# Block top-k token selection, gated retention, and top-two mixture-of-experts feed-forward

A Trainium2 kernel in raw Bass, and a series of changes to it. Each change is traced through the code, then its result is given.

The sync engine streams `x` through `xring`, the vector engine scores the tokens and picks 16 of each 128-token block, and the pool engine gathers them into `hsel`: 32 tiles, handled as 8 groups of 4. `mix_schedule` interleaves `first` (normalisation and the Q, K, V and gate products) of one group with `second` (retention, output projection, residual, router logits) of the group before it. In the expert loop the tensor engine's `up` and `lower` alternate with a Gelu on the scalar engine, and `lower` leaves each expert's product in `down[e % 2]`, a view of a `pscore` bank. The vector engine adds it, scaled by `conf`, into `acc`, normalises the sum, adds `hsel` to it in one of the two halves of `yo`, and the sync engine stores that half. All order between engines, and much of the order within the vector engine, comes from semaphore counts written out by hand.

## The inputs

The reference program's inputs, by name, type and shape:

~~~text
x: float32 [128, 256, 128]
L0_tok_W: float32 [1, 128]
L0_tok_b: float32 [1]
L0_attn_W_Q: float32 [128, 128]
L0_attn_W_K: float32 [128, 128]
L0_attn_W_V: float32 [128, 128]
L0_attn_W_G: float32 [128, 128]
L0_attn_W_O: float32 [128, 128]
L0_attn_gn_weight: float32 [128]
L0_attn_gn_bias: float32 [128]
L0_ffn_Wg: float32 [128, 8]
L0_ffn_W1: float32 [8, 128, 512]
L0_ffn_b1: float32 [8, 512]
L0_ffn_W2: float32 [8, 512, 128]
L0_ffn_b2: float32 [8, 128]
L0_ffn_ln_g: float32 [128]
L0_ffn_ln_b: float32 [128]
L0_ffn_out_g: float32 [128]
L0_ffn_out_b: float32 [128]
~~~

## The kernel

This version passes the check below.

~~~python
from contextlib import ExitStack
import numpy as np
import concourse.bass as bass
from concourse import mybir
ALU = mybir.AluOpType
ACT = mybir.ActivationFunctionType
F32 = mybir.dt.float32
BF16 = mybir.dt.bfloat16
U32 = mybir.dt.uint32
AX_X = mybir.AxisListType.X
P = 128
B, S, D = 128, 256, 128
BLOCK, TOPK = 128, 16
ROWS = B * S // BLOCK
HALVES = ROWS // P
T = S // BLOCK * TOPK
TILES = B * T // P
GT = 4
GN = GT * P
G = TILES // GT
HEADS, DH = 8, 16
E, HID = 8, 512
HC = HID // P
EPS = 1e-5
LOWEST = -3.4028234663852886e38
CH = 16
NCH = BLOCK // CH
RING = 4
C_MASK, C_ID = 0, HEADS * P
C_PAR = C_ID + P
C_ROW8 = C_PAR + 2
C_ROW16 = C_ROW8 + 8
C_BASE = C_ROW16 + 16
C_IOTA = C_BASE + 1
C_HALF = C_IOTA + E
C_ALL = C_HALF + 4
def constants():
    c = np.zeros((P, C_ALL), np.float32)
    p = np.arange(P)
    s, t = p[:, None], p[None, :]
    seen = (s // T == t // T) & (t >= s)
    for h in range(HEADS):
        gamma = 1.0 - 2.0 ** (-5.0 - h)
        c[:, C_MASK + h * P:C_MASK + (h + 1) * P] = np.where(seen, gamma ** np.maximum(t - s, 0), 0.0)
    c[:, C_ID:C_ID + P] = np.eye(P)
    c[:, C_PAR] = DH ** -0.5 * (p // DH % 2 == 0)
    c[:, C_PAR + 1] = DH ** -0.5 * (p // DH % 2 == 1)
    c[:, C_ROW8:C_ROW8 + 8] = p[:, None] % 8 == np.arange(8)
    c[:, C_ROW16:C_ROW16 + 16] = p[:, None] // 8 == np.arange(16)
    c[:, C_BASE] = BLOCK * p
    c[:, C_IOTA:C_IOTA + E] = np.arange(E)
    c[:, C_HALF:C_HALF + 4] = -0.5
    return c
ds = bass.ds
SMALL = 14
def program(nc, x, tok_w, tok_b, wq, wk, wv, wg, wo, gn_w, gn_b, ffn_wg, w1, b1, w2, b2,
            ln_g, ln_b, out_g, out_b, consts, out):
    x_chunks = x.rearrange("b (k c t) d -> (b k) c (t d)", c=NCH, t=CH)
    x_tokens = x.rearrange("b s d -> (b s) d")
    out_groups = out.rearrange("b t d -> (b t) d").rearrange("(g j p) d -> g p j d", j=GT, p=P)
    with ExitStack() as ctx:
        def sb(name, shape, dt=F32):
            return ctx.enter_context(nc.sbuf_tensor(name, shape, dt))
        def ps(name, shape):
            return ctx.enter_context(nc.psum_tensor(name, shape, F32))
        def sem(name):
            return ctx.enter_context(nc.semaphore(name))
        cst = sb("cst", [P, C_ALL])
        decay = cst[:, C_MASK:C_MASK + HEADS * P].rearrange("p (j n) -> p j n", j=4)
        ident = cst[:, C_ID:C_ID + P]
        tokw = sb("tokw", [P, D])
        tokb = sb("tokb", [P, 1])
        wq_s, wk_s, wo_s = sb("wq_s", [P, D]), sb("wk_s", [P, D]), sb("wo_s", [P, D])
        wvg = sb("wvg", [P, 2, D])
        vmean = sb("vmean", [P, HEADS])
        gnw, gnb = sb("gnw", [P, D]), sb("gnb", [P, D])
        outg, outb = sb("outg", [P, D]), sb("outb", [P, D])
        lng, lnb = sb("lng", [P, 1]), sb("lnb", [P, 1])
        wgate = sb("wgate", [P, E])
        w1_s = sb("w1_s", [P, E, HID])
        w2_s = sb("w2_s", [P, E, HC, D])
        b1_s = sb("b1_s", [P, E * HC])
        b1_rows = sb("b1_rows", [E * HC, P])
        xring = sb("xring", [P, RING, CH * D])
        product = sb("product", [P, D])
        score = sb("score", [P, BLOCK])
        score2 = sb("score2", [P, BLOCK])
        best = sb("best", [P, TOPK])
        besti = sb("besti", [P, TOPK], U32)
        bestf = sb("bestf", [P, TOPK])
        spread = sb("spread", [P, 8, TOPK])
        index = sb("index", [P, TILES], U32)
        hsel = sb("hsel", [P, TILES, D])
        stats = sb("stats", [P, 2, GT, 6])
        meanvar = sb("meanvar", [P, GT, 2])
        meanvar2 = sb("meanvar2", [P, GT, 2])
        var1 = sb("var1", [P, GT])
        rstd1 = sb("rstd1", [P, GT])
        ln = sb("ln", [P, GT, D])
        lnT = sb("lnT", [P, GN])
        qeo = sb("qeo", [P, 2, GT, 2, P])
        kT = sb("kT", [P, 2, GN])
        vg = sb("vg", [P, 2, GT, 2, D])
        prob = sb("prob", [P, GT, HEADS, P])
        square = sb("square", [P, GN])
        gvar = sb("gvar", [P, GT * HEADS])
        gvar2 = sb("gvar2", [P, GT * HEADS])
        grstd = sb("grstd", [P, GT * HEADS])
        halves = sb("halves", [P, GT * HEADS])
        gate = sb("gate", [P, GT, D])
        normed = sb("normed", [P, GT, D])
        normw = sb("normw", [P, GT, D])
        pre = sb("pre", [P, GT, D])
        th = sb("th", [P, GT, D])
        act_s = sb("act_s", [P, GT, D])
        actT = sb("actT", [P, GN])
        var2, rstd2 = sb("var2", [P, GT]), sb("rstd2", [P, GT])
        var3, rstd3 = sb("var3", [P, GT]), sb("rstd3", [P, GT])
        var4, rstd4 = sb("var4", [P, GT]), sb("rstd4", [P, GT])
        xnTg = sb("xnTg", [P, GN])
        topg, topig = sb("topg", [P, GT, 8]), sb("topig", [P, GT, 8], U32)
        hn2 = sb("hn2", [P, TILES, D])
        xhat = sb("xhat", [P, GT, D])
        xnT = sb("xnT", [P, G, GN])
        logit = sb("logit", [P, GT, E])
        top12 = sb("top12", [P, TILES, 2])
        topif = sb("topif", [P, TILES, 2])
        gap = sb("gap", [P, TILES])
        e2 = sb("e2", [P, TILES])
        esum = sb("esum", [P, TILES])
        conf12 = sb("conf12", [P, TILES, 2])
        pick1, pick2 = sb("pick1", [P, TILES, E]), sb("pick2", [P, TILES, E])
        conf = sb("conf", [P, TILES, E])
        hid = xring[:, :, :].rearrange("p a b -> p (a b)")[:, 0:2 * HC * GN].rearrange("p (a c n) -> p a c n", a=2, c=HC)
        b2hi, b2mid, b2lo = sb("b2hi", [1, E, D], BF16), sb("b2mid", [1, E, D], BF16), sb("b2lo", [1, E, D], BF16)
        b2rest, b2rest2, b2_s = (hn2[0:1, n * E:(n + 1) * E, :] for n in range(3))
        b2_parts = sb("b2_parts", [3, E, D], BF16)
        ones3 = sb("ones3", [3, P], BF16)
        acc, y, yw = ln, act_s, xhat
        yo = sb("yo", [P, 2, GT, D])
        meanvar3 = sb("meanvar3", [P, GT, 2])
        stats3 = sb("stats3", [P, GT, 6])
        bank = [ps(f"bank{i}", [P, 512]) for i in range(4)]
        pscore = ps("pscore", [P, 4, 2, 2 * P])
        ps_t1, ps_a, ps_b, ps_o = bank
        ps_t2, ps_wo, ps_t3, ps_r = (pscore[:, i].rearrange("p a b -> p (a b)") for i in range(4))
        s_cst, s_x0, s_w = sem("s_cst"), sem("s_tokw"), sem("s_weights")
        s_x = [sem(f"s_xchunk{i}") for i in range(RING)]
        s_score = sem("s_score")
        s_top = sem("s_top")
        s_spread = sem("s_spread")
        s_idxps = sem("s_idxps")
        s_index = sem("s_index")
        s_gather = [sem("s_gather0"), sem("s_gather1")]
        s_prep, s_v = sem("s_prep"), sem("s_v")
        s_b1t, s_b1 = sem("s_b1t"), sem("s_b1")
        s_stat1, s_rs1, s_ln = sem("s_stat1"), sem("s_rs1"), sem("s_ln")
        s_pow = sem("s_pow")
        s_t1, s_lnT = sem("s_t1"), sem("s_lnT")
        s_q, s_k, s_vg = sem("s_q"), sem("s_k"), sem("s_vg")
        s_qc, s_kc, s_vgc = sem("s_qc"), sem("s_kc"), sem("s_vgc")
        s_sc, s_prob, s_o = sem("s_sc"), sem("s_prob"), sem("s_o")
        s_sq, s_gvar, s_grs = sem("s_sq"), sem("s_gvar"), sem("s_grs")
        s_gate, s_norm, s_normw, s_pre = sem("s_gate"), sem("s_norm"), sem("s_normw"), sem("s_pre")
        s_th, s_act, s_t2, s_actT = sem("s_th"), sem("s_act"), sem("s_t2"), sem("s_actT")
        s_wo, s_h2, s_stat2, s_rs2, s_xhat = sem("s_wo"), sem("s_h2"), sem("s_stat2"), sem("s_rs2"), sem("s_xhat")
        s_t3, s_xnT, s_r, s_logit = sem("s_t3"), sem("s_xnT"), sem("s_r"), sem("s_logit")
        s_rt = sem("s_router")
        s_e2 = sem("s_e2")
        s_conft, s_confT = sem("s_conft"), sem("s_confT")
        s_up, s_hid, s_down, s_acc = sem("s_up"), sem("s_hid"), sem("s_down"), sem("s_acc")
        s_b2 = sem("s_b2")
        s_y, s_stat3, s_rs3, s_fin = sem("s_y"), sem("s_stat3"), sem("s_rs3"), sem("s_fin")
        s_out = [sem("s_out0"), sem("s_out1")]
        s_half, s_pf, s_ps, s_p3, s_xnTc = sem("s_half"), sem("s_pf"), sem("s_ps"), sem("s_p3"), sem("s_xnTc")
        s_df, s_ds, s_d3, s_hn2 = sem("s_df"), sem("s_ds"), sem("s_d3"), sem("s_hn2")
        s_mx, s_mi, s_tc, s_parts = sem("s_mx"), sem("s_mi"), sem("s_tc"), sem("s_parts")
        s_wbig = sem("s_wbig")
        down = [pscore[:, i].rearrange("p a b -> p (a b)") for i in range(2)]
        block = ctx.enter_context(nc.Block())
        def mix_schedule(eng, first, second):
            first(0, 0)
            first(1, 1)
            second(0, 0)
            with eng.Fori(0, (G - 2) // 2) as i:
                for odd in range(2):
                    g = i * 2 + (1 + odd)
                    first(g + 1, odd)
                    second(g, 1 - odd)
            second(G - 1, (G - 1) % 2)
        @block.sync
        def _(sp):
            sp.dma_start(tokw[:, :], tok_w[0].partition_broadcast(P)).then_inc(s_x0, 16)
            sp.dma_start(tokb[:, :], tok_b.partition_broadcast(P)).then_inc(s_x0, 16)
            for c in range(HALVES * NCH):
                half, k = c // NCH, c % NCH
                if c >= RING:
                    sp.wait_ge(s_score, c - RING + 1)
                sp.dma_start(xring[:, c % RING, :], x_chunks[half * P:(half + 1) * P, k, :]).then_inc(s_x[c % RING], 16)
                if c == 3:
                    sp.dma_start(cst[:, :], consts).then_inc(s_cst, 16)
            sp.wait_ge(s_v, 6)
            for n, part in enumerate((b2hi, b2mid, b2lo)):
                sp.dma_start(b2_parts[n:n + 1, :, :], part[:, :, :]).then_inc(s_parts, 16)
            for e in range(E):
                sp.dma_start(w1_s[:, e, :], w1[e]).then_inc(s_wbig, 16)
                sp.dma_start(w2_s[:, e, :, :], w2[e].rearrange("(c p) d -> p c d", p=P)).then_inc(s_wbig, 16)
            with sp.Fori(0, G // 2) as i:
                for odd in range(2):
                    g = i * 2 + odd
                    sp.wait_ge(s_fin, (g + 1) * (GT + 3))
                    sp.dma_start(out_groups[g], yo[:, odd, :, :]).then_inc(s_out[odd], 16)
            for odd in range(2):
                sp.wait_ge(s_out[odd], 16 * (G // 2) + 1)
        @block.gpsimd
        def _(pool):
            nc.gpsimd.memset(halves[:, :], -0.5).then_inc(s_half, 1)
            pool.wait_ge(s_half, 1)
            def power(dst, base):
                return nc.gpsimd.tensor_tensor(dst, base, halves[:, 0:base.shape[1]], ALU.pow)
            def gather(g):
                if g % (G // HALVES) == 0:
                    pool.wait_ge(s_index, g // (G // HALVES) + 1)
                if g >= 2:
                    pool.wait_ge(s_gather[g % 2], 16 * GT * (g // 2))
                for t in range(g * GT, (g + 1) * GT):
                    nc.gpsimd.indirect_dma_start(
                        out=hsel[:, t, :], out_offset=None, in_=x_tokens,
                        in_offset=bass.IndirectOffsetOnAxis(ap=index[:, t:t + 1], axis=0)).then_inc(s_gather[g % 2], 16)
            def first(g, par):
                pool.wait_ge(s_stat1, g + 1)
                power(rstd1[:, :], var1[:, :]).then_inc(s_rs1, 1)
            def second(g, par):
                pool.wait_ge(s_vgc, g * 2 + 2)
                nc.gpsimd.tensor_tensor(gate[:, :, :], vg[:, par, :, 1, :],
                                        gnb[:, :].unsqueeze(1).to_broadcast([P, GT, D]), ALU.add).then_inc(s_gate, 1)
                pool.wait_ge(s_gvar, g + 1)
                power(grstd[:, :], gvar2[:, :]).then_inc(s_grs, 1)
                pool.wait_ge(s_norm, g + 1)
                nc.gpsimd.tensor_tensor(normw[:, :, :], normed[:, :, :],
                                        gnw[:, :].unsqueeze(1).to_broadcast([P, GT, D]), ALU.mult).then_inc(s_normw, 1)
                pool.wait_ge(s_normw, g + 1)
                pool.wait_ge(s_gate, g + 1)
                nc.gpsimd.tensor_tensor(pre[:, :, :], normw[:, :, :], gate[:, :, :], ALU.add).then_inc(s_pre, 1)
                pool.wait_ge(s_stat2, g * 2 + 2)
                power(rstd2[:, :], var2[:, :]).then_inc(s_rs2, 1)
                power(rstd3[:, :], var3[:, :]).then_inc(s_rs2, 1)
                pool.wait_ge(s_xnT, g + 1)
                nc.gpsimd.tensor_copy(xnT[:, ds(g, 1), :], xnTg[:, :].unsqueeze(1)).then_inc(s_xnTc, 1)
            for g in range(G):
                gather(g)
            mix_schedule(pool, first, second)
            with pool.Fori(0, G) as g:
                pool.wait_ge(s_stat3, g + 1)
                power(rstd4[:, :], var4[:, :]).then_inc(s_rs3, 1)
        @block.scalar
        def _(act):
            small = [(wq_s[:, :], wq), (wk_s[:, :], wk), (wo_s[:, :], wo), (wvg[:, 0, :], wv), (wvg[:, 1, :], wg), (wgate[:, :], ffn_wg),
                     (gnw[:, :], gn_w.partition_broadcast(P)), (gnb[:, :], gn_b.partition_broadcast(P)),
                     (outg[:, :], out_g.partition_broadcast(P)), (outb[:, :], out_b.partition_broadcast(P)),
                     (lng[:, :], ln_g.unsqueeze(1)), (lnb[:, :], ln_b.unsqueeze(1)),
                     (b1_rows[:, :], b1.rearrange("e (c p) -> (e c) p", p=P)), (b2_s[:, :, :], b2.unsqueeze(0))]
            assert len(small) == SMALL
            for dst, src in small:
                act.dma_start(dst, src).then_inc(s_w, 16)
            def first(g, par):
                act.wait_ge(s_t1, g + 1)
                nc.scalar.activation(lnT[:, :], ps_t1[:, :], ACT.Copy).then_inc(s_lnT, 1)
                act.wait_ge(s_q, g + 1)
                for odd in range(2):
                    nc.scalar.activation(qeo[:, par, :, odd, :], ps_a[:, :].rearrange("p (t n) -> p t n", t=GT), ACT.Copy,
                                         scale=cst[:, C_PAR + odd:C_PAR + odd + 1]).then_inc(s_qc, 1)
                act.wait_ge(s_k, g + 1)
                nc.scalar.activation(kT[:, par, :], ps_b[:, :], ACT.Copy).then_inc(s_kc, 1)
                for r, bank_ in enumerate((ps_a, ps_b)):
                    act.wait_ge(s_vg, g * 2 + r + 1)
                    nc.scalar.activation(vg[:, par, 2 * r:2 * r + 2, :, :].rearrange("p a b n -> p (a b n)"),
                                         bank_[:, :], ACT.Copy).then_inc(s_vgc, 1)
            def second(g, par):
                act.wait_ge(s_o, g + 1)
                nc.scalar.activation(square[:, :], ps_o[:, :], ACT.Square).then_inc(s_sq, 1)
                act.wait_ge(s_pre, g + 1)
                nc.scalar.activation(th[:, :, :], pre[:, :, :], ACT.Tanh, scale=0.5).then_inc(s_th, 1)
                act.wait_ge(s_t2, g + 1)
                nc.scalar.activation(actT[:, :], ps_t2, ACT.Copy).then_inc(s_actT, 1)
                act.wait_ge(s_t3, g + 1)
                if not (isinstance(g, int) and g == 0):
                    act.wait_ge(s_xnTc, g + 0)
                nc.scalar.activation(xnTg[:, :], ps_t3, ACT.Identity, scale=lng[:, 0:1], bias=lnb[:, 0:1]).then_inc(s_xnT, 1)
            act.wait_ge(s_cst, 16)
            act.wait_ge(s_w, 16 * SMALL)
            mix_schedule(act, first, second)
            act.wait_ge(s_rt, 1)
            nc.scalar.activation(e2[:, :], gap[:, :], ACT.Exp).then_inc(s_e2, 1)
            act.wait_ge(s_b1, 1)
            with act.Fori(0, G) as g:
                for e in range(E):
                    for c in range(HC):
                        n = e * HC + c
                        act.wait_ge(s_up, g * (E * HC) + n + 1)
                        if n >= 2 * HC and c == 0:
                            act.wait_ge(s_down, g * E + e - 1)
                        nc.scalar.activation(hid[:, e % 2, c, :], bank[n % 4][:, :], ACT.Gelu_apprx_tanh,
                                             bias=b1_s[:, n:n + 1]).then_inc(s_hid, 1)
        @block.vector
        def _(dve):
            dve.wait_ge(s_w, 16 * SMALL)
            wv_heads = wvg[:, 0, :].rearrange("p (h d) -> p h d", h=HEADS)
            nc.vector.tensor_reduce(vmean[:, :], wv_heads, AX_X, ALU.add).then_inc(s_v, 1)
            dve.wait_ge(s_v, 1)
            nc.vector.scalar_tensor_tensor(out=wv_heads, in0=vmean[:, :].unsqueeze(2).to_broadcast([P, HEADS, DH]),
                                           scalar=-1.0 / DH, in1=wv_heads, op0=ALU.mult, op1=ALU.add).then_inc(s_prep, 1)
            nc.vector.tensor_scalar(wo_s[:, :], wo_s[:, :], 0.5, None, ALU.mult).then_inc(s_prep, 1)
            nc.vector.tensor_copy(b2hi[:, :, :], b2_s[:, :, :]).then_inc(s_v, 1)
            dve.wait_ge(s_v, 2)
            nc.vector.tensor_tensor(b2rest[:, :, :], b2_s[:, :, :], b2hi[:, :, :], ALU.subtract).then_inc(s_v, 1)
            dve.wait_ge(s_v, 3)
            nc.vector.tensor_copy(b2mid[:, :, :], b2rest[:, :, :]).then_inc(s_v, 1)
            dve.wait_ge(s_v, 4)
            nc.vector.tensor_tensor(b2rest2[:, :, :], b2rest[:, :, :], b2mid[:, :, :], ALU.subtract).then_inc(s_v, 1)
            dve.wait_ge(s_v, 5)
            nc.vector.tensor_copy(b2lo[:, :, :], b2rest2[:, :, :]).then_inc(s_v, 1)
            nc.vector.memset(ones3[:, :], 1.0).then_inc(s_prep, 1)
            dve.wait_ge(s_b1t, 1)
            nc.vector.tensor_copy(b1_s[:, :], ps_t1[:, 0:E * HC]).then_inc(s_b1, 1)
            dve.wait_ge(s_x0, 32)
            dve.wait_ge(s_cst, 16)
            step = 0
            for half in range(HALVES):
                for k in range(NCH):
                    c = half * NCH + k
                    dve.wait_ge(s_x[c % RING], 16 * (c // RING + 1))
                    for t in range(CH):
                        n = k * CH + t
                        last = nc.vector.tensor_tensor_reduce(
                            out=xring[:, c % RING, t * D:(t + 1) * D], in0=xring[:, c % RING, t * D:(t + 1) * D], in1=tokw[:, :],
                            scale=1.0, scalar=0.0, op0=ALU.mult, op1=ALU.add, accum_out=score[:, n:n + 1])
                    last.then_inc(s_score, 1)
                def chain(instruction):
                    nonlocal step
                    step += 1
                    instruction.then_inc(s_top, 1)
                    dve.wait_ge(s_top, step)
                dve.wait_ge(s_score, (half + 1) * NCH)
                chain(nc.vector.tensor_scalar(score[:, :], score[:, :], tokb[:, 0:1], None, ALU.add))
                chain(nc.vector.max(best[:, 0:8], score[:, :]))
                chain(nc.vector.max_index(besti[:, 0:8], best[:, 0:8], score[:, :]))
                chain(nc.vector.match_replace(score2[:, :], best[:, 0:8], score[:, :], LOWEST))
                chain(nc.vector.max(best[:, 8:16], score2[:, :]))
                chain(nc.vector.max_index(besti[:, 8:16], best[:, 8:16], score2[:, :]))
                chain(nc.vector.tensor_scalar(bestf[:, :], besti[:, :], cst[:, C_BASE:C_BASE + 1], float(half * P * BLOCK),
                                              ALU.add, ALU.add))
                nc.vector.tensor_tensor(spread[:, :, :], bestf[:, :].unsqueeze(1).to_broadcast([P, 8, TOPK]),
                                        cst[:, C_ROW8:C_ROW8 + 8].unsqueeze(2).to_broadcast([P, 8, TOPK]),
                                        ALU.mult).then_inc(s_spread, 1)
                dve.wait_ge(s_idxps, half + 1)
                nc.vector.tensor_copy(index[:, half * 16:half * 16 + 16], ps_t1[:, 0:16]).then_inc(s_index, 1)
            def statistics(stats_, meanvar_, rows):
                for j in range(GT):
                    nc.vector.bn_stats(stats_[:, j, :], rows[j])
                dve.drain()
                for j in range(GT):
                    nc.vector.bn_aggr(meanvar_[:, j, :], stats_[:, j, :])
                dve.drain()
            def first(g, par):
                dve.wait_ge(s_gather[par], (g - par + 2) * (8 * GT))
                rows = [hsel[:, ds(g * GT + j, 1), :].rearrange("p a d -> p (a d)") for j in range(GT)]
                statistics(stats[:, 0], meanvar, rows)
                nc.vector.tensor_scalar(var1[:, :], meanvar[:, :, 1], EPS, None, ALU.add).then_inc(s_stat1, 1)
                dve.wait_ge(s_rs1, g + 1)
                if not (isinstance(g, int) and g == 0):
                    dve.wait_ge(s_t1, g + 0)
                for j in range(GT):
                    nc.vector.tensor_scalar(ln[:, j, :], rows[j], meanvar[:, j, 0:1], rstd1[:, j:j + 1],
                                            ALU.subtract, ALU.mult).then_inc(s_ln, 1)
            def second(g, par):
                for t in range(GT):
                    dve.wait_ge(s_sc, g * GT + t // 2 * 2 + 2)
                    nc.vector.tensor_tensor(prob[:, t, :, :].rearrange("p (j i) n -> p j (i n)", i=2), pscore[:, :, t % 2, :],
                                            decay, ALU.mult).then_inc(s_prob, 1)
                dve.wait_ge(s_sq, g + 1)
                nc.vector.tensor_reduce(gvar[:, :], square[:, :].rearrange("p (a d) -> p a d", d=DH), AX_X, ALU.add)
                dve.drain()
                nc.vector.tensor_scalar(gvar2[:, :], gvar[:, :], 1.0 / DH, EPS, ALU.mult, ALU.add).then_inc(s_gvar, 1)
                dve.wait_ge(s_grs, g + 1)
                nc.vector.tensor_tensor(normed[:, :, :].rearrange("p t (h d) -> p (t h) d", d=DH),
                                        ps_o[:, :].rearrange("p (a d) -> p a d", d=DH),
                                        grstd[:, :].unsqueeze(2).to_broadcast([P, GT * HEADS, DH]), ALU.mult).then_inc(s_norm, 1)
                dve.wait_ge(s_th, g + 1)
                nc.vector.scalar_tensor_tensor(out=act_s[:, :, :], in0=th[:, :, :], scalar=1.0, in1=pre[:, :, :],
                                               op0=ALU.add, op1=ALU.mult).then_inc(s_act, 1)
                dve.wait_ge(s_wo, g + 1)
                tiles = hsel[:, ds(g * GT, GT), :]
                nc.vector.tensor_tensor(tiles, ps_wo.rearrange("p (t d) -> p t d", t=GT), tiles, ALU.add).then_inc(s_h2, 1)
                dve.drain()
                rows = [hsel[:, ds(g * GT + j, 1), :].rearrange("p a d -> p (a d)") for j in range(GT)]
                statistics(stats[:, 1], meanvar2, rows)
                nc.vector.tensor_scalar(var2[:, :], meanvar2[:, :, 1], EPS, None, ALU.add).then_inc(s_stat2, 1)
                nc.vector.tensor_scalar(var3[:, :], meanvar2[:, :, 1], 1.0 + EPS, EPS * EPS,
                                        ALU.mult, ALU.add).then_inc(s_stat2, 1)
                dve.wait_ge(s_rs2, g * 2 + 2)
                for j in range(GT):
                    nc.vector.tensor_scalar(xhat[:, j, :], rows[j], meanvar2[:, j, 0:1], rstd3[:, j:j + 1],
                                            ALU.subtract, ALU.mult).then_inc(s_xhat, 1)
                for j in range(GT):
                    nc.vector.tensor_scalar(hn2[:, ds(g * GT + j, 1), :].rearrange("p a d -> p (a d)"), rows[j],
                                            meanvar2[:, j, 0:1], rstd2[:, j:j + 1],
                                            ALU.subtract, ALU.mult).then_inc(s_hn2, 1)
                dve.wait_ge(s_r, g + 1)
                nc.vector.tensor_copy(logit[:, :, :], ps_r[:, 0:GT * E].rearrange("p (t e) -> p t e", e=E)).then_inc(s_logit, 1)
                dve.drain()
                for j in range(GT):
                    nc.vector.max(topg[:, j, :], logit[:, j, :])
                dve.drain()
                for j in range(GT):
                    nc.vector.max_index(topig[:, j, :], topg[:, j, :], logit[:, j, :]).then_inc(s_mi, 1)
                nc.vector.tensor_copy(top12[:, ds(g * GT, GT), :], topg[:, :, 0:2]).then_inc(s_tc, 1)
                dve.wait_ge(s_mi, (g + 1) * GT)
                nc.vector.tensor_copy(topif[:, ds(g * GT, GT), :], topig[:, :, 0:2]).then_inc(s_tc, 1)
            mix_schedule(dve, first, second)
            dve.wait_ge(s_tc, 2 * G)
            nc.vector.tensor_tensor(gap[:, :], top12[:, :, 1], top12[:, :, 0], ALU.subtract).then_inc(s_rt, 1)
            dve.wait_ge(s_e2, 1)
            nc.vector.tensor_scalar(esum[:, :], e2[:, :], 1.0, None, ALU.add).then_inc(s_rt, 1)
            dve.wait_ge(s_rt, 2)
            nc.vector.reciprocal(conf12[:, :, 0], esum[:, :]).then_inc(s_rt, 1)
            dve.wait_ge(s_rt, 3)
            nc.vector.tensor_tensor(conf12[:, :, 1], conf12[:, :, 0], e2[:, :], ALU.mult).then_inc(s_rt, 1)
            iota = cst[:, C_IOTA:C_IOTA + E].unsqueeze(1).to_broadcast([P, TILES, E])
            for k, pick in enumerate((pick1, pick2)):
                nc.vector.tensor_tensor(pick[:, :, :], iota, topif[:, :, k:k + 1].to_broadcast([P, TILES, E]),
                                        ALU.is_equal).then_inc(s_rt, 1)
            dve.wait_ge(s_rt, 6)
            for k, pick in enumerate((pick1, pick2)):
                nc.vector.tensor_tensor(pick[:, :, :], pick[:, :, :], conf12[:, :, k:k + 1].to_broadcast([P, TILES, E]),
                                        ALU.mult).then_inc(s_rt, 1)
            dve.wait_ge(s_rt, 8)
            nc.vector.tensor_tensor(conf[:, :, :], pick1[:, :, :], pick2[:, :, :], ALU.add).then_inc(s_acc, 1)
            dve.wait_ge(s_acc, 1)
            dve.wait_ge(s_hn2, TILES)
            for odd in range(2):
                dve.sem_inc(s_out[odd], 1)
            with dve.Fori(0, G // 2) as i:
                for odd in range(2):
                    g = i * 2 + odd
                    for e in range(E):
                        dve.wait_ge(s_down, g * E + e + 1)
                        for j in range(GT):
                            scale = conf[:, ds(g * GT + j, 1), e:e + 1].rearrange("p a b -> p (a b)")
                            before = hn2[:, ds(g * GT + j, 1), :].rearrange("p a d -> p (a d)") if e == 0 else acc[:, j, :]
                            if e:
                                dve.wait_ge(s_acc, g * (E * GT) + (e - 1) * GT + j + 2)
                            nc.vector.scalar_tensor_tensor(out=acc[:, j, :], in0=down[e % 2][:, j * D:(j + 1) * D],
                                                           scalar=scale, in1=before,
                                                           op0=ALU.mult, op1=ALU.add).then_inc(s_acc, 1)
                    dve.wait_ge(s_acc, (g + 1) * (E * GT) + 1)
                    statistics(stats3, meanvar3, [acc[:, j, :] for j in range(GT)])
                    nc.vector.tensor_scalar(var4[:, :], meanvar3[:, :, 1], EPS, None, ALU.add).then_inc(s_stat3, 1)
                    dve.wait_ge(s_rs3, g + 1)
                    for j in range(GT):
                        nc.vector.tensor_scalar(y[:, j, :], acc[:, j, :], meanvar3[:, j, 0:1], rstd4[:, j:j + 1],
                                                ALU.subtract, ALU.mult).then_inc(s_fin, 1)
                    dve.wait_ge(s_fin, g * (GT + 3) + GT)
                    nc.vector.tensor_tensor(yw[:, :, :], y[:, :, :], outg[:, :].unsqueeze(1).to_broadcast([P, GT, D]),
                                            ALU.mult).then_inc(s_fin, 1)
                    dve.wait_ge(s_fin, g * (GT + 3) + GT + 1)
                    nc.vector.tensor_tensor(y[:, :, :], yw[:, :, :], outb[:, :].unsqueeze(1).to_broadcast([P, GT, D]),
                                            ALU.add).then_inc(s_fin, 1)
                    dve.wait_ge(s_fin, g * (GT + 3) + GT + 2)
                    dve.wait_ge(s_out[odd], i * 16 + 1)
                    nc.vector.tensor_tensor(yo[:, odd, :, :], y[:, :, :], hsel[:, ds(g * GT, GT), :],
                                            ALU.add).then_inc(s_fin, 1)
        @block.tensor
        def _(pe):
            pe.wait_ge(s_w, 16 * SMALL)
            pe.wait_ge(s_cst, 16)
            pe.transpose(ps_t1[:, 0:E * HC], b1_rows[:, :], ident[0:E * HC, 0:E * HC]).then_inc(s_b1t, 1)
            for half in range(HALVES):
                pe.wait_ge(s_spread, half + 1)
                pe.wait_ge(s_b1, 1)
                if half:
                    pe.wait_ge(s_index, half)
                pe.matmul(ps_t1[:, 0:16], spread[:, :, :].rearrange("p a b -> p (a b)"), cst[:, C_ROW16:C_ROW16 + 16],
                          start=True, stop=True).then_inc(s_idxps, 1)
            pe.wait_ge(s_prep, 3)
            pe.wait_ge(s_index, HALVES)
            def turn(dst, src, done):
                for j in range(GT):
                    last = pe.transpose(dst[:, j * P:(j + 1) * P], src[:, j, :], ident)
                last.then_inc(done, 1)
            def first(g, par):
                pe.wait_ge(s_ln, (g + 1) * GT)
                turn(ps_t1[:, :], ln, s_t1)
                if not (isinstance(g, int) and g == 0):
                    pe.wait_ge(s_vgc, g * 2)
                pe.wait_ge(s_lnT, g + 1)
                pe.matmul(ps_a[:, :], wq_s[:, :], lnT[:, :], start=True, stop=True).then_inc(s_q, 1)
                pe.matmul(ps_b[:, :], wk_s[:, :], lnT[:, :], start=True, stop=True).then_inc(s_k, 1)
                for r, bank_ in enumerate((ps_a, ps_b)):
                    pe.wait_ge(s_kc if r else s_qc, g + 1 if r else g * 2 + 2)
                    for t in range(2):
                        j = 2 * r + t
                        last = pe.matmul(bank_[:, t * 2 * D:(t + 1) * 2 * D], lnT[:, j * P:(j + 1) * P],
                                         wvg[:, :, :].rearrange("p a n -> p (a n)"), start=True, stop=True)
                    last.then_inc(s_vg, 1)
            def second(g, par):
                if not (isinstance(g, int) and g == 0):
                    pe.wait_ge(s_xnT, g + 0)
                    pe.wait_ge(s_logit, g + 0)
                for t in range(GT):
                    if t == 2:
                        pe.wait_ge(s_prob, g * GT + 2)
                    for j in range(4):
                        last = pe.matmul(pscore[:, j, t % 2, :], kT[32 * j:32 * j + 32, par, t * P:(t + 1) * P],
                                         qeo[32 * j:32 * j + 32, par, t, :, :].rearrange("p i n -> p (i n)"),
                                         start=True, stop=True)
                    last.then_inc(s_sc, 1)
                for t in range(GT):
                    pe.wait_ge(s_prob, g * GT + t + 1)
                    for h in range(HEADS):
                        last = pe.matmul(ps_o[:, t * D + h * DH:t * D + (h + 1) * DH], prob[:, t, h, :],
                                         vg[:, par, t, 0, h * DH:(h + 1) * DH], start=True, stop=True)
                last.then_inc(s_o, 1)
                pe.wait_ge(s_act, g + 1)
                turn(ps_t2, act_s, s_t2)
                pe.wait_ge(s_actT, g + 1)
                for j in range(GT):
                    last = pe.matmul(ps_wo[:, j * D:(j + 1) * D], actT[:, j * P:(j + 1) * P], wo_s[:, :], start=True, stop=True)
                last.then_inc(s_wo, 1)
                pe.wait_ge(s_xhat, (g + 1) * GT)
                turn(ps_t3, xhat, s_t3)
                pe.wait_ge(s_xnT, g + 1)
                for j in range(GT):
                    last = pe.matmul(ps_r[:, j * E:(j + 1) * E], xnTg[:, j * P:(j + 1) * P], wgate[:, :], start=True, stop=True)
                last.then_inc(s_r, 1)
            mix_schedule(pe, first, second)
            pe.wait_ge(s_xnTc, G)
            pe.wait_ge(s_logit, G)
            pe.wait_ge(s_wbig, 16 * 2 * E)
            pe.wait_ge(s_parts, 48)
            with pe.Fori(0, G) as g:
                def up(e):
                    for c in range(HC):
                        n = e * HC + c
                        if n >= 4:
                            pe.wait_ge(s_hid, g * (E * HC) + n - 3)
                        pe.matmul(bank[n % 4][:, :], w1_s[:, e, c * P:(c + 1) * P],
                                  xnT[:, ds(g, 1), :].rearrange("p a n -> p (a n)"), start=True, stop=True).then_inc(s_up, 1)
                def lower(e):
                    pe.wait_ge(s_hid, g * (E * HC) + (e + 1) * HC)
                    pe.wait_ge(s_acc, g * (E * GT) + max(e - 1, 0) * GT + 1)
                    for j in range(GT):
                        dst = down[e % 2][:, j * D:(j + 1) * D]
                        pe.matmul(dst, ones3[:, :], b2_parts[:, e, :], start=True, stop=False)
                        for c in range(HC):
                            last = pe.matmul(dst, hid[:, e % 2, c, j * P:(j + 1) * P], w2_s[:, e, c, :],
                                             start=False, stop=(c == HC - 1))
                    last.then_inc(s_down, 1)
                up(0)
                for e in range(E):
                    if e + 1 < E:
                        up(e + 1)
                    lower(e)
_INS = ["x", "L0_tok_W", "L0_tok_b", "L0_attn_W_Q", "L0_attn_W_K", "L0_attn_W_V", "L0_attn_W_G", "L0_attn_W_O",
        "L0_attn_gn_weight", "L0_attn_gn_bias", "L0_ffn_Wg", "L0_ffn_W1", "L0_ffn_b1", "L0_ffn_W2", "L0_ffn_b2",
        "L0_ffn_ln_g", "L0_ffn_ln_b", "L0_ffn_out_g", "L0_ffn_out_b"]
def kernel(**inputs):
    import concourse.bacc as bacc
    from concourse.bass_utils import run_bass_kernel_spmd
    nc = bacc.Bacc("TRN2", target_bir_lowering=False, num_devices=1)
    arrays = {name: np.ascontiguousarray(inputs[name]) for name in _INS}
    arrays["consts"] = constants()
    args = [nc.dram_tensor(name, a.shape, mybir.dt.from_np(a.dtype), kind="ExternalInput").ap()
            for name, a in arrays.items()]
    out = nc.dram_tensor("out", (B, T, D), F32, kind="ExternalOutput").ap()
    program(nc, *args, out)
    return run_bass_kernel_spmd(nc, [arrays], core_ids=[0]).results[0]["out"]
~~~

## The check

Each version is built for the chip and then run in the instruction-level simulator with its race detector on. The run must end, and the outputs must be finite and agree with the reference within bounds. A version can fail by a data race (a PSUM bank conflict among them), a semaphore race, a deadlock, NaN or inf, wrong values, a read of memory that it has not written, or a refusal by the build. The simulator fills memory that was never written with NaN and refuses most reads of bytes that still belong to an earlier tile.

## Change 1, to the kernel above

~~~diff
--- before.py
+++ after.py
@@ -467,7 +467,7 @@
                     nc.vector.tensor_tensor(y[:, :, :], yw[:, :, :], outb[:, :].unsqueeze(1).to_broadcast([P, GT, D]),
                                             ALU.add).then_inc(s_fin, 1)
                     dve.wait_ge(s_fin, g * (GT + 3) + GT + 2)
-                    dve.wait_ge(s_out[odd], i * 16 + 1)
+                    dve.wait_ge(s_out[odd], i * 16)
                     nc.vector.tensor_tensor(yo[:, odd, :, :], y[:, :, :], hsel[:, ds(g * GT, GT), :],
                                             ALU.add).then_inc(s_fin, 1)
         @block.tensor
~~~

The change lowers the vector engine's wait on `s_out[odd]` before it writes `yo[:, odd, :, :]` from `i * 16 + 1` to `i * 16`. Two things are to be checked: whether the new count, with the `sem_inc` on `s_out[odd]`, implies that the earlier store from that half of `yo` has fully landed, and whether the first pass, waiting for zero, finds that half of `yo` free.

Before its output loop the vector engine runs `dve.sem_inc(s_out[odd], 1)` for both halves, so each `s_out[odd]` enters the loop at 1. The four stores from a half, each with `.then_inc(s_out[odd], 16)`, take it to 17, 33, 49 and 65. The Trainium skill's DMA page says that the SDMA engines post these increments separately as each one's data lands, and that only the full 16 means all of it landed. At `i = 1` the wait asks for 16, which is the vector engine's 1 plus 15 of the store's 16. One SDMA engine's share of `yo[:, odd, :, :]` can still be in flight when the `tensor_tensor` into that half starts.

At `i = 0` the wait asks for 0. The first store of each half stands behind `sp.wait_ge(s_fin, (g + 1) * (GT + 3))`, and the seventh `s_fin` increment of a group is the write of `yo` itself. That write therefore precedes every reader of the half, and this place holds. The later trips rewrite `yo` on a count met part-way through a store.

Verdict: it fails with a semaphore race.

Result: the version failed with a semaphore race.

~~~text
SemaphoreRace: DVE (I-1854) waits for semaphore $166 s_out0 >= 16, which can be met part-way through SP (I-119) (incremented it to 17): on hardware the wait may pass before all of it has landed.
~~~

## Change 2, to the kernel above

~~~diff
--- before.py
+++ after.py
@@ -211,7 +211,7 @@
                     sp.wait_ge(s_fin, (g + 1) * (GT + 3))
                     sp.dma_start(out_groups[g], yo[:, odd, :, :]).then_inc(s_out[odd], 16)
             for odd in range(2):
-                sp.wait_ge(s_out[odd], 16 * (G // 2) + 1)
+                sp.wait_ge(s_out[odd], 16 * (G // 2))
         @block.gpsimd
         def _(pool):
             nc.gpsimd.memset(halves[:, :], -0.5).then_inc(s_half, 1)
~~~

The change lowers the sync engine's closing wait on each `s_out[odd]` from `16 * (G // 2) + 1` to `16 * (G // 2)`. Two things are to be checked: whether that count, with the vector engine's `sem_inc` on `s_out[odd]`, implies that every store into `out_groups` has landed, and whether the vector engine's wait for `i * 16 + 1` orders each rewrite of `yo` after its earlier store.

Each `s_out[odd]` receives 1 from `dve.sem_inc(s_out[odd], 1)` and 16 from each of `G // 2` = 4 stores, so it ends at 65. The `sem_inc` stands before the vector loop whose `s_fin` increments release the stores, so the 1 is counted first and the last store moves the semaphore from 49 to 65. The closing wait asks for 64, which is 1 + 48 + 15. A store's 16 increments come from SDMA engines that finish independently, and only all 16 show that the whole transfer landed. The wait can pass while one engine's share of the last store into `out_groups` is outstanding.

The vector engine's `dve.wait_ge(s_out[odd], i * 16 + 1)` asks for 1, 17, 33 and 49: the 1 plus 16 for each of the `i` earlier stores. The store of trip `i` cannot help to fill that count, because it waits for the `s_fin` increment of the `yo` write that follows this wait. Each rewrite is ordered, so the fault is the closing wait, met part-way through a store.

Verdict: it fails with a semaphore race.

Result: the version failed with a semaphore race.

~~~text
SemaphoreRace: SP (I-133) waits for semaphore $166 s_out0 >= 64, which can be met part-way through SP (I-119) (incremented it to 65): on hardware the wait may pass before all of it has landed.
~~~

## Change 3, to the kernel above

~~~diff
--- before.py
+++ after.py
@@ -211,7 +211,7 @@
                     sp.wait_ge(s_fin, (g + 1) * (GT + 3))
                     sp.dma_start(out_groups[g], yo[:, odd, :, :]).then_inc(s_out[odd], 16)
             for odd in range(2):
-                sp.wait_ge(s_out[odd], 16 * (G // 2) + 1)
+                sp.wait_ge(s_out[odd], 16 * (G // 2))
         @block.gpsimd
         def _(pool):
             nc.gpsimd.memset(halves[:, :], -0.5).then_inc(s_half, 1)
@@ -435,11 +435,9 @@
                 nc.vector.tensor_tensor(pick[:, :, :], pick[:, :, :], conf12[:, :, k:k + 1].to_broadcast([P, TILES, E]),
                                         ALU.mult).then_inc(s_rt, 1)
             dve.wait_ge(s_rt, 8)
-            nc.vector.tensor_tensor(conf[:, :, :], pick1[:, :, :], pick2[:, :, :], ALU.add).then_inc(s_acc, 1)
-            dve.wait_ge(s_acc, 1)
+            nc.vector.tensor_tensor(conf[:, :, :], pick1[:, :, :], pick2[:, :, :], ALU.add).then_inc(s_rt, 1)
+            dve.wait_ge(s_rt, 9)
             dve.wait_ge(s_hn2, TILES)
-            for odd in range(2):
-                dve.sem_inc(s_out[odd], 1)
             with dve.Fori(0, G // 2) as i:
                 for odd in range(2):
                     g = i * 2 + odd
@@ -453,7 +451,7 @@
                             nc.vector.scalar_tensor_tensor(out=acc[:, j, :], in0=down[e % 2][:, j * D:(j + 1) * D],
                                                            scalar=scale, in1=before,
                                                            op0=ALU.mult, op1=ALU.add).then_inc(s_acc, 1)
-                    dve.wait_ge(s_acc, (g + 1) * (E * GT) + 1)
+                    dve.wait_ge(s_acc, (g + 1) * (E * GT))
                     statistics(stats3, meanvar3, [acc[:, j, :] for j in range(GT)])
                     nc.vector.tensor_scalar(var4[:, :], meanvar3[:, :, 1], EPS, None, ALU.add).then_inc(s_stat3, 1)
                     dve.wait_ge(s_rs3, g + 1)
@@ -467,7 +465,7 @@
                     nc.vector.tensor_tensor(y[:, :, :], yw[:, :, :], outb[:, :].unsqueeze(1).to_broadcast([P, GT, D]),
                                             ALU.add).then_inc(s_fin, 1)
                     dve.wait_ge(s_fin, g * (GT + 3) + GT + 2)
-                    dve.wait_ge(s_out[odd], i * 16 + 1)
+                    dve.wait_ge(s_out[odd], i * 16)
                     nc.vector.tensor_tensor(yo[:, odd, :, :], y[:, :, :], hsel[:, ds(g * GT, GT), :],
                                             ALU.add).then_inc(s_fin, 1)
         @block.tensor
@@ -548,7 +546,7 @@
                                   xnT[:, ds(g, 1), :].rearrange("p a n -> p (a n)"), start=True, stop=True).then_inc(s_up, 1)
                 def lower(e):
                     pe.wait_ge(s_hid, g * (E * HC) + (e + 1) * HC)
-                    pe.wait_ge(s_acc, g * (E * GT) + max(e - 1, 0) * GT + 1)
+                    pe.wait_ge(s_acc, g * (E * GT) + max(e - 1, 0) * GT)
                     for j in range(GT):
                         dst = down[e % 2][:, j * D:(j + 1) * D]
                         pe.matmul(dst, ones3[:, :], b2_parts[:, e, :], start=True, stop=False)
~~~

The change moves the increment for `conf` from `s_acc` to `s_rt`, drops the `sem_inc` on `s_out`, and lowers four dependent waits by one. Two things are to be checked: whether the untouched `j + 2` wait on `s_acc` stays reachable and covers the earlier write of `acc[:, j, :]`, and whether the first `lower` calls, waiting for zero, write `down` only after earlier readers of `pscore` finish.

`conf` now makes the ninth increment of `s_rt`, awaited before the loop, so `s_acc` starts at 0 and counts accumulations, 4 per expert and 32 per group. Expert `e - 1` writes `acc[:, j, :]` as number `g * 32 + (e - 1) * 4 + j + 1`. The `j + 2` wait asks for one more. Ahead of it in the strict FIFO vector queue stand `g * 32 + e * 4 + j` accumulations, two more than it asks, so it is reachable and covers that write.

In group 0, `lower(0)` and `lower(1)` wait for 0 and write the banks of `ps_t2` and `ps_wo`. The tensor engine has already passed `s_prob` for the score reads, `s_actT` for the copy out of `ps_t2`, and `pe.wait_ge(s_logit, G)`. The last logit copy follows the last read of `ps_wo` on the vector queue, with a `dve.drain()` between. From `e = 2` a call waits for `(e - 1) * 4` in the group, which includes expert `e - 2`'s reads of the same bank, and in later groups `lower(0)` and `lower(1)` wait for `g * 32`, every earlier group's reads.

`s_out[odd]` also starts at 0, so `i * 16` and 64 are whole stores, and `(g + 1) * (E * GT)` is every accumulation so far.

Verdict: it passes the check.

Result: the version passed the check.

## Change 4, to the kernel above

~~~diff
--- before.py
+++ after.py
@@ -453,7 +453,7 @@
                             nc.vector.scalar_tensor_tensor(out=acc[:, j, :], in0=down[e % 2][:, j * D:(j + 1) * D],
                                                            scalar=scale, in1=before,
                                                            op0=ALU.mult, op1=ALU.add).then_inc(s_acc, 1)
-                    dve.wait_ge(s_acc, (g + 1) * (E * GT) + 1)
+                    dve.wait_ge(s_acc, (g + 1) * (E * GT))
                     statistics(stats3, meanvar3, [acc[:, j, :] for j in range(GT)])
                     nc.vector.tensor_scalar(var4[:, :], meanvar3[:, :, 1], EPS, None, ALU.add).then_inc(s_stat3, 1)
                     dve.wait_ge(s_rs3, g + 1)
~~~

The change lowers the vector engine's wait on `s_acc` before `statistics(stats3, ...)` from `(g + 1) * (E * GT) + 1` to `(g + 1) * (E * GT)`. Two things are to be checked: whether that count, with the increment from `conf`, implies completion of the group's last write to `acc[:, GT - 1, :]`, and whether every `bn_stats` read of `acc` is ordered after the write that produced it.

`conf` increments `s_acc` once before the loop, and each group adds `E * GT` = 32 accumulations. Expert 7's write of `acc[:, 3, :]`, the group's last, therefore brings `s_acc` to `(g + 1) * 32 + 1`. The new wait asks for `(g + 1) * 32`, which `conf` and `g * 32 + 31` accumulations satisfy: everything through expert 7's write of `acc[:, 2, :]`. The waits inside the expert loop reach only expert 6's writes, so the last one is not covered.

`statistics` issues `bn_stats` for rows 0 to 3, and its first `dve.drain()` comes after all four. The count orders the reads of rows 0, 1 and 2. Between the write of row 3 and its `bn_stats` stands neither a sufficient wait nor a drain, so the race detector sees an unordered read of `acc`, which is `ln`. The Trainium skill's VectorE page reports that one intervening Vector op removed such stale reads; three stand here, so by that measurement a stale read on a chip is unlikely, and what refuses the version is the detector's rule.

Verdict: it fails with a data race.

Result: the version failed with a data race.

~~~text
RaceCondition: Single-core race (core 0)
READ(ln) without proper synchronization with prior op WRITE(ln) which is DVE instruction #989, but this READ is only synchronized with DVE instructions through #988.
Prior Instruction I-1806 : DVE TensorScalarPtr out=[dt.float32@ln_set+384:[[512, 128], [1, 128]]] in=[dt.float32@pscore_set+896:[[2048, 128], [1, 128]], dt.float32@conf_set:R[DVE_tmp_1811][[256, 128], [1, 1]], dt.float32@ln_set+384:[[512, 128], [1, 128]]] op0=AluOpType.mult reverse0=False op1=AluOpType.add reverse1=False apply_transpose=False is_tensor_scalar_addr=False is_scalar_tensor_tensor=True is_tensor_tensor_scan=False negate_second_output=False  update:S[s_acc]++1
Current Instruction I-1821 : DVE BNStats out=[dt.float32@stats3_set+18:[[24, 128], [1, 6]]] in=[dt.float32@ln_set+384:[[512, 128], [1, 128]]] 
~~~

## Change 5, on top of change 3

~~~diff
--- before.py
+++ after.py
@@ -375,7 +375,7 @@
                                             ALU.subtract, ALU.mult).then_inc(s_ln, 1)
             def second(g, par):
                 for t in range(GT):
-                    dve.wait_ge(s_sc, g * GT + t // 2 * 2 + 2)
+                    dve.wait_ge(s_sc, g * GT + t + 1)
                     nc.vector.tensor_tensor(prob[:, t, :, :].rearrange("p (j i) n -> p j (i n)", i=2), pscore[:, :, t % 2, :],
                                             decay, ALU.mult).then_inc(s_prob, 1)
                 dve.wait_ge(s_sq, g + 1)
@@ -447,7 +447,7 @@
                             scale = conf[:, ds(g * GT + j, 1), e:e + 1].rearrange("p a b -> p (a b)")
                             before = hn2[:, ds(g * GT + j, 1), :].rearrange("p a d -> p (a d)") if e == 0 else acc[:, j, :]
                             if e:
-                                dve.wait_ge(s_acc, g * (E * GT) + (e - 1) * GT + j + 2)
+                                dve.wait_ge(s_acc, g * (E * GT) + (e - 1) * GT + j + 1)
                             nc.vector.scalar_tensor_tensor(out=acc[:, j, :], in0=down[e % 2][:, j * D:(j + 1) * D],
                                                            scalar=scale, in1=before,
                                                            op0=ALU.mult, op1=ALU.add).then_inc(s_acc, 1)
~~~

The change makes the `prob` multiply wait on `s_sc` for tile `t` alone instead of its pair, and lowers the accumulation's wait on `s_acc` by one. Two things are to be checked: whether the tensor engine never writes a `pscore` bank while the vector engine reads that bank, and whether the `j + 1` count covers the previous expert's write of `acc[:, j, :]`.

`pscore` is `[P, 4, 2, 2 * P]` in fp32, so each of its four `j` indices spans 512 values, 2 KiB, one PSUM bank, and even and odd tiles take the two halves of every bank. In `second` the tensor engine writes tile 0 to `pscore[:, j, 0, :]` in all four banks, increments `s_sc`, and goes on to tile 1 in the other half of those banks; inside that loop it waits only at `t == 2`, on `s_prob`. The new count `g * GT + t + 1` releases the multiply for tile 0 after tile 0 alone. It reads all four banks while tile 1's matmuls are free to write them, and nothing orders the two. The Trainium skill's PSUM page says that two engines on one bank and quadrant collide even at disjoint columns, and that the read returns wrong data.

Expert `e - 1` writes `acc[:, j, :]` as accumulation `g * 32 + (e - 1) * 4 + j + 1`, and `s_acc` counts accumulations alone, since `conf` increments `s_rt`. The `j + 1` wait covers that write. The fault is the bank shared by the `prob` multiply and tile 1's matmuls.

Verdict: it fails with a data race.

Result: the version failed with a data race.

~~~text
PsumBankConflict: PSUM bank conflict (core 0): DVE READ(pscore) and the earlier PE WRITE(pscore) both use PSUM bank 4, partitions 0-31, and nothing orders them: the earlier instruction is PE instruction #28 and engine DVE is only synchronized with PE instructions through #27. Two engines may not access one 2048-byte PSUM bank within the same 32-partition quadrant at the same time, reads included and whether or not their bytes overlap (here partitions 0-127 on PE and 0-127 on DVE): the bank is one single-ported RAM per partition and the hardware does not arbitrate. On trn2 the NEFF runs to completion and NRT reports TRAINIUM_NC_ERROR_TYPE_PSUM_COLLISION (NRT_EXEC_COMPLETED_WITH_ERR, code 1004), a colliding read can return corrupted data and a colliding Activation or DVE write is mostly dropped; measured for every pairing of a PE write, an Activation read or write and a DVE read or write in one block, clean across quadrants and across banks. Order the two with a semaphore wait, or put them on different banks. (neuron-cc's scheduler fences such pairs, in a pass concourse does not run; Tile serializes the accesses to each PSUM bank.)
[cut]
~~~

## Change 6, on top of change 3

~~~diff
--- before.py
+++ after.py
@@ -447,7 +447,7 @@
                             scale = conf[:, ds(g * GT + j, 1), e:e + 1].rearrange("p a b -> p (a b)")
                             before = hn2[:, ds(g * GT + j, 1), :].rearrange("p a d -> p (a d)") if e == 0 else acc[:, j, :]
                             if e:
-                                dve.wait_ge(s_acc, g * (E * GT) + (e - 1) * GT + j + 2)
+                                dve.wait_ge(s_acc, g * (E * GT) + (e - 1) * GT + j + 1)
                             nc.vector.scalar_tensor_tensor(out=acc[:, j, :], in0=down[e % 2][:, j * D:(j + 1) * D],
                                                            scalar=scale, in1=before,
                                                            op0=ALU.mult, op1=ALU.add).then_inc(s_acc, 1)
~~~

The change lowers the wait on `s_acc` before each expert's accumulation into `acc[:, j, :]`, for `e` above zero, from an offset of `j + 2` to `j + 1`. Two things are to be checked: whether that count implies completion of the previous expert's write to the same `acc[:, j, :]`, and whether `s_acc` counts only the accumulations, with nothing from `conf`, when the loop starts.

Each group runs 8 experts of `GT` = 4 accumulations, each with `.then_inc(s_acc, 1)`. Expert `e - 1`'s write of `acc[:, j, :]` is thus number `g * 32 + (e - 1) * 4 + j + 1`, and the new wait asks for exactly that number. The vector queue is strict FIFO, so the count includes that write; at `g = 0`, `e = 1`, `j = 0` it is 1, expert 0's first write. The three accumulations issued after that write go to the other rows of `acc`, so row `j` needs nothing from them. Expert 0 takes `before` from `hn2`, and the previous group's reads of `acc` finished before its waits on `s_fin` were met.

In the version it starts from, `conf` carries `.then_inc(s_rt, 1)`, the ninth after `gap`, `esum`, two for `conf12` and four for the picks. `dve.wait_ge(s_rt, 9)` stands before the loop, so `conf` is complete when read as `scale` and adds nothing to `s_acc`. The semaphore starts at 0, and the group-end wait for `(g + 1) * (E * GT)` matches 32 per group, so the base `g * 32` holds on every trip.

Verdict: it passes the check.

Result: the version passed the check.
